# A change to a kernel

A Trainium2 kernel in raw Bass. Each change is traced through the code before it is run; then its result is given, and at the end why.

## The inputs

From the reference program:

~~~python
kernel_name = 'mk_sandwich_d1_jaxref_r8_a56e11'
_drawn_inputs = setup_inputs
def setup_inputs(seed: int=0):
    np.random.seed(seed)
    _w = jnp.asarray
    def _L0_attn_setup():
        import jax, jax.numpy as jnp
        import numpy as np
        DIM = 128
        BATCH = 4
        SEQ = 512
        key = jax.random.key(seed)
        ks = jax.random.split(key, 5)
        s = 1.0 / np.sqrt(DIM)
        x = jax.random.normal(ks[0], (BATCH, SEQ, DIM), dtype=jnp.float32)
        W_in = jax.random.uniform(ks[1], (DIM, DIM), jnp.float32, -s, s)
        b_in = jax.random.uniform(ks[2], (DIM,), jnp.float32, -s, s)
        W_out = jax.random.uniform(ks[3], (DIM, DIM), jnp.float32, -s, s)
        b_out = jax.random.uniform(ks[4], (DIM,), jnp.float32, -s, s)
        decay = jnp.float32(0.25)
        mix = jnp.float32(0.5)
        return {'x': x, 'W_in': W_in, 'b_in': b_in, 'W_out': W_out, 'b_out': b_out, 'decay': decay, 'mix': mix}
    _L0_attn_in = _L0_attn_setup()
    def _L0_ffn_setup():
        import jax, jax.numpy as jnp
        import numpy as np
        E = 8
        TOPK = 2
        D = 128
        F = 512
        B, S = (2, 64)
        def _gmm(x, W, expert_onehot):
            return jnp.einsum('te,td,edf->tf', expert_onehot, x, W)
        key = jax.random.key(seed)
        k1, k2, k3, k4, k5 = jax.random.split(key, 5)
        scale_d = 1.0 / np.sqrt(D)
        scale_f = 1.0 / np.sqrt(F)
        return {'inputs': jax.random.normal(k1, (B, S, D), jnp.float32), 'gate_kernel': jax.random.normal(k2, (D, E), jnp.float32) * scale_d, 'w0': jax.random.normal(k3, (E, D, F), jnp.float32) * scale_d, 'w1': jax.random.normal(k4, (E, D, F), jnp.float32) * scale_d, 'wo': jax.random.normal(k5, (E, F, D), jnp.float32) * scale_f}
    _L0_ffn_in = _L0_ffn_setup()
    _d = {'L0_attn_x': _L0_attn_in['x'], 'L0_attn_W_in': _L0_attn_in['W_in'], 'L0_attn_b_in': _L0_attn_in['b_in'], 'L0_attn_W_out': _L0_attn_in['W_out'], 'L0_attn_b_out': _L0_attn_in['b_out'], 'L0_attn_decay': _L0_attn_in['decay'], 'L0_attn_mix': _L0_attn_in['mix'], 'L0_ffn_gate_kernel': _L0_ffn_in['gate_kernel'], 'L0_ffn_w0': _L0_ffn_in['w0'], 'L0_ffn_w1': _L0_ffn_in['w1'], 'L0_ffn_wo': _L0_ffn_in['wo']}
    _x0 = _d['L0_attn_x']
    _d['L0_attn_x'] = jax.random.normal(jax.random.fold_in(jax.random.key(seed), 1), (8, 512, 128), dtype=_x0.dtype)
    del _x0
    return _d
def setup_inputs(seed=0):
    import zlib
    import numpy as np
    out = dict(_drawn_inputs(seed))
    spreads = {}
    factors = {}
    for name, (base, spread) in spreads.items():
        noise = np.random.default_rng([zlib.crc32(name.encode()), seed]).standard_normal(out[name].shape)
        drawn = base * np.exp(spread * noise) if base else spread * noise
        out[name] = jnp.asarray(drawn.astype(out[name].dtype))
    for name, factor in factors.items():
        out[name] = (out[name] * factor).astype(out[name].dtype)
    return out
~~~

## The kernel

This version passes the check below. Parts that the changes do not touch are left out, as marked.

~~~python
from contextlib import ExitStack
import concourse.bass as bass
from concourse import mybir
F32 = mybir.dt.float32
F32R = mybir.dt.float32r
BF16 = mybir.dt.bfloat16
I32 = mybir.dt.int32
U32 = mybir.dt.uint32
ALU = mybir.AluOpType
ACT = mybir.ActivationFunctionType
AX = mybir.AxisListType
P = 128
B, S, D = 8, 512, 128
E, F, K = 8, 512, 2
T = B * S
G = S // P
FC = F // P
EPS = 1e-5
REGION = T + P
ROW = D + 3
TILES = T * K // P + E - 1
SPARE = TILES - T * K // P
NO_PAIR = 2 * K * T
WCOLS = E * F
W_CHUNKS = WCOLS // D
BIAS_ROWS = 96
STEP = 8
# ... lines 28 to 34 stand in the diff
ROWS = 3
REST = 4
# ... lines 37 to 44 stand in the diff
    with ctx:
        def sb(name, shape, dt=F32):
            return ctx.enter_context(nc.sbuf_tensor("sb_" + name, shape, dt))
        def sem(name):
            return ctx.enter_context(nc.semaphore(name))
        def pair(name, shape, dt=F32):
# ... lines 51 to 54 left out
        w_raw = sb("w_raw", [P, 3 * WCOLS])
# ... lines 56 to 69 left out
        ones_f = sb("ones_f", [P, P])
# ... lines 71 to 81 left out
        tile_f = sb("tile_f", [P, LAST_TILES])
# ... lines 83 to 93 left out
        early = sb("early", [P, 12 * S])
# ... lines 95 to 103 left out
        onehot = pair("onehot", [P, K, G, E], BF16)
        taken = pair("taken", [P, G + 1, E], BF16)
        rank_f = pair("rank_f", [P, G, E])
        place4 = pair("place4_", [P, K, G, E])
        place = [sb(f"place{n}", [P, K, G], I32) for n in range(ROWS)]
# ... lines 109 to 126 stand in the diff
        tile_row_i = sb("tile_row_i", [P, TILES], I32)
        pad_start_i = sb("pad_start_i", [P, E], I32)
        taken_rows = sb("taken_rows", [P, RING, ROW])
        y_rows = [sb(f"y_rows{n}", [P, D]) for n in range(Y_SLOTS)]
# ... lines 131 to 133 left out
        y_pair = pair("y_pair", [P, PAIRS], I32)
        x_hi, x_lo = pair("x_hi", [P, P], F32R), pair("x_lo", [P, P], F32R)
        gatedT = pair("gatedT", [P, F])
# ... lines 137 to 152 stand in the diff
        bank = [ctx.enter_context(nc.psum_tensor(f"bank{n}", [P, 512], F32)) for n in range(8)]
        p_xeT, p_l1, p_l2, p_gatedT = bank[:4]
# ... lines 155 to 158 left out
        def p_second(b):
            return bank[5] if b == 1 else bank[7]
        def before_in(bank_of, b):
            return max([n for n in range(b) if bank_of(n) is bank_of(b)], default=-1)
        s_x = [sem(f"x_in{n}") for n in range(5)]
        s_small, s_bias_in = sem("small_in"), sem("bias_in")
        s_w_in = [sem("w0_in"), sem("w1_in"), sem("wo_in")]
        s_w_hi, s_w0_lo, s_w1_lo = sem("w_hi"), sem("w0_lo"), sem("w1_lo")
        s_pool_const, s_pool_step, s_const = sem("pool_const"), sem("pool_step"), sem("const")
        s_wT_ps, s_wT = sem("wT_ps"), sem("wT")
        s_apart = sem("waited_apart")
# ... lines 170 to 173 left out
        a = {n: sem("a_" + n) for n in names_a.split()}
        s_sent = [sem(f"rows_sent{n}") for n in range(ROWS)]
        rest = {n: sem("rest_" + n) for n in "stats mv sd rs nm".split()}
        s_spare, s_pads = sem("spare_rows"), sem("pads")
        s_b, s_table = sem("table_step"), sem("table")
        names_c = ("xeT_ps x_hi x_lo l1_ps l2_ps silu gated gatedT_ps gatedT y_ps y not_first y_pair "
                   "tanh signed y_weight")
# ... lines 181 to 189 stand in the diff
                eng.wait_ge(s, value)
        def wait_apart(eng, s, value):
            eng.wait_ge(s, value).then_inc(s_apart, 1)
        def sent_by(b):
            return 16 * K * G * (b // ROWS + 1)
        def tiles_of_phase(p):
            first = STEP * (p - 1)
            return range(first, first + STEP if p < PHASES else TILES)
# ... lines 198 to 206 left out
        def sums(n):
            return half_of_pairs(n // G, 0)[:, n % G, :]
# ... lines 209 to 213 left out
        def is_batch(b):
            return 0 <= b < B
        block = ctx.enter_context(nc.Block())
        @block.sync
        def _(sp):
            tokens = x_in.rearrange("b (j p) d -> p (b j) d", p=P)
            def load_x(n, first, end):
                sp.dma_start(x[:, first * G:end * G],
                             tokens[:, first * G:end * G]).then_inc(s_x[n], 16)
# ... lines 223 to 228 left out
            sp.dma_start(b_rows[:], b_out_in.rearrange("(o n) -> o n", o=1).broadcast_to(
                [BIAS_ROWS, D])).then_inc(s_bias_in, 16)
            load_x(1, 1, 2)
            load_x(2, 2, 3)
            sp.wait_ge(s_small, 16 * 6)
# ... lines 234 to 244 left out
            for p in range(1, PHASES + 1):
                if p == PHASES:
                    sp.wait_ge(a["count"], B)
# ... lines 248 to 252 left out
                sp.wait_ge(s_table, p)
                for b in range(max(0, p - ROWS + 1), p + 1):
                    sp.wait_ge(s_sent[b % ROWS], sent_by(b))
                if p == PHASES:
                    sp.wait_ge(s_pads, 16 * E)
                    sp.wait_ge(s_spare, 16 * SPARE)
                for t in tiles_of_phase(p):
                    wait(sp, c["y_pair"], (t - RING) // PAIRS + 1)
                    load_tile(t)
# ... lines 262 to 284 stand in the diff
            pool.memset(before_b[:], 1.0)
            pool.memset(ones_f[:], 1.0)
# ... lines 287 to 303 left out
            def late_power(k, late, b, mv, sd, rs):
                pool.wait_ge(a[f"mv{k}"], b + 1)
                pool.tensor_tensor(sd[:], mv[:, :, 1], eps[:].broadcast_to([P, G]),
                                   ALU.add).then_inc(a[f"late{k}"], 1)
# ... lines 308 to 343 left out
            def one_over_sd(g, first, end):
                pool.wait_ge(d["mv"], end)
                pool.tensor_tensor(
                    sd4[:, first * G:end * G], mv4[:, first * G:end * G, 1],
                    eps[:].broadcast_to([P, (end - first) * G]), ALU.add).then_inc(d["sd"], 1)
                pool.wait_ge(d["sd"], g + 1)
                pool.tensor_tensor(
                    rs4[:, first * G:end * G], sd4[:, first * G:end * G],
                    minus_half[:].broadcast_to([P, (end - first) * G]),
                    ALU.pow).then_inc(d["rs"], 1)
# ... lines 354 to 360 stand in the diff
                subtract_hi(pool, first, size // 2)
                subtract_hi(pool, first + size // 2, size // 2).then_inc(s_w0_lo, 1)
            for b in (0, 1):
                for n in range(K * G):
                    send_row(b, n)
# ... lines 366 to 382 stand in the diff
                act.dma_start(to[:], of.rearrange("(o n) -> o n", o=1).broadcast_to(
                    [P, 1])).then_inc(s_small, 16)
# ... lines 385 to 389 left out
            def root(k, b, mv, sd):
                act.wait_ge(a[f"mv{k}"], b + 1)
                act.activation(sd[b % 2][:], mv[b % 2][:, :, 1], ACT.Sqrt,
                               bias=eps[:]).then_inc(a[f"sd{k}"], 1)
            def rest_root():
                act.wait_ge(rest["mv"], 1)
                act.activation(rest_sd[:], rest_mv[:, :, 1], ACT.Sqrt,
                               bias=eps[:]).then_inc(rest["sd"], 1)
            def normalise1(b, first, end):
                rs, nm, at = rs1[b % 2], nm1[b % 2], 0
                if b >= REST:
                    rs, nm, at = rest_rs, rest_nm, (b - REST) * G
                if first == 0 and b < REST:
                    act.wait_ge(a["nm1"], b + 1)
                elif first == 0:
                    act.wait_ge(rest["nm"], 1)
                for j in range(first, end):
                    last = act.activation(xn1[b % 2][:, j, :], x_tile(b, j), ACT.Identity,
                                          scale=rs[:, at + j:at + j + 1],
                                          bias=nm[:, at + j:at + j + 1])
                if end == G:
                    last.then_inc(a["xn1"], 1)
            def shift(b):
# ... lines 413 to 415 left out
                act.activation(shifted[b % 2][:, 1:S], p_first(b)[:, 0:S - 1], ACT.Copy,
                               scale=one_minus_mix[:]).then_inc(a["shifted"], 1)
            def relu(b):
                act.wait_ge(a["hidden_ps"], b + 1)
                act.activation(hidden[b % 2], p_first(b)[:], ACT.Relu,
                               bias=b_in[:]).then_inc(a["hidden"], 1)
            def normalise3(b, first, end):
                n, to = b % 2, row[b % ROWS]
# ... lines 424 to 428 left out
                for j in range(first, end):
                    last = act.activation(to[:, j, 0:D], x_tile(b, j), ACT.Identity,
                                          scale=rs3[n][:, j:j + 1], bias=nm3[n][:, j:j + 1])
# ... lines 432 to 481 left out
            def take_y(t):
                if is_tile(t):
# ... lines 484 to 488 left out
                    act.activation(y_rows[t % Y_SLOTS][:], p_y[t % 2][:, 0:D], ACT.Copy,
                                   scale=y_weight[group % 2][:, t % PAIRS:t % PAIRS + 1]
                                   ).then_inc(c["y"], 1)
            def tanh_of_gaps(t):
                if not is_tile(t) or (t % PAIRS != PAIRS - 1 and t != TILES - 1):
                    return
                first, group = t - t % PAIRS, t // PAIRS
# ... lines 496 to 509 stand in the diff
            shift(0)
            root(1, 1, mv1, sd1)
# ... lines 512 to 546 left out
            for k, s, t in slots():
# ... lines 548 to 550 left out
                a_slot(k, s, 0)
                gate_curve(t - 1)
# ... lines 553 to 562 stand in the diff
            dve.memset(minus_half[:], -0.5)
            for n in range(2):
# ... lines 565 to 571 stand in the diff
                dve.wait_ge(s_pool_const, 1)
                dve.tensor_copy(expert_f[:], expert_i[:])
                dve.tensor_scalar(region_f[:], expert_i[:], float(REGION), None, ALU.mult)
# ... lines 575 to 577 left out
                dve.tensor_scalar(one_minus_mix[:], mix[:], -1.0, 1.0, ALU.mult,
                                  ALU.add).then_inc(s_const, 1)
# ... lines 580 to 584 left out
                dve.tensor_copy(w_outT[:], p_wT[:, D:2 * D]).then_inc(s_wT, 1)
            def split_bias():
# ... lines 587 to 589 left out
                dve.tensor_tensor(b_rest, b_rows[:], b_part[0][:],
                                  ALU.subtract).then_inc(s_const, 1)
# ... lines 592 to 594 left out
                dve.tensor_tensor(b_rest2, b_rest, b_part[1][:],
                                  ALU.subtract).then_inc(s_const, 1)
# ... lines 597 to 671 left out
            def add_nm2(b):
                if b == 0:
                    dve.wait_ge(a["nm2"], B)
                    dve.wait_ge(a["xn2"], B)
                dve.tensor_tensor(x[:, b * G:(b + 1) * G], x[:, b * G:(b + 1) * G],
                                  nm2[:, b * G:(b + 1) * G, None].broadcast_to([P, G, D]),
                                  ALU.add).then_inc(d["x1"], 1)
# ... lines 679 to 701 left out
            def choose(b):
# ... lines 703 to 707 left out
                dve.tensor_tensor(
                    onehot[n][:].rearrange("p k j e -> p (k j) e"),
                    expert_f[:, None, :].broadcast_to([P, K * G, E]),
                    choice_f[n][:].rearrange("p k j -> p (k j)")[:, :, None].broadcast_to(
                        [P, K * G, E]), ALU.is_equal).then_inc(a["onehot"], 1)
                dve.tensor_copy(row[b % ROWS][:, :, D + 1], choice_f[n][:, 0, :])
                dve.wait_ge(a["onehot"], b + 1)
                dve.tensor_tensor(taken[n][:, 0:G, :], onehot[n][:, 0], onehot[n][:, 1],
                                  ALU.add).then_inc(a["taken"], 1)
                dve.wait_ge(a["taken"], b + 1)
                with nc.allow_low_precision("whole numbers up to 32"):
                    dve.tensor_reduce(taken[1 - n][:, G, :],
                                      taken[n][:].rearrange("p j e -> p e j"), axis=AX.X,
                                      op=ALU.add).then_inc(a["total"], 1)
            def put(b):
                n = b % 2
                dve.wait_ge(a["rank_ps"], b + 1)
                dve.tensor_tensor(rank_f[n][:],
# ... lines 726 to 732 stand in the diff
                    dve.tensor_tensor(pad_start_i[:], p_second(b)[:, G * E:(G + 1) * E],
                                      region_f[:], ALU.add)
                dve.tensor_scalar(count_i[n][:], p_second(b)[:, G * E:(G + 1) * E],
                                  float(P - 1 if b == B - 1 else 0), None,
                                  ALU.add).then_inc(a["count"], 1)
# ... lines 738 to 743 left out
                with nc.allow_low_precision("whole numbers below 2 ** 24"):
                    dve.tensor_reduce(place[b % ROWS][:], place4[n][:], axis=AX.X,
                                      op=ALU.add).then_inc(a["place"], 1)
            steps = [0]
            def signal(ins):
                steps[0] += 1
                ins.then_inc(s_b, 1)
                return steps[0]
            done = {}
            def full_tiles(p):
                dve.wait_ge(a["count"], p + 1)
                done["tiles"] = signal(dve.tensor_scalar(
                    tiles_i[:], count_i[p % 2][:], P.bit_length() - 1, None,
                    ALU.arith_shift_right))
                dve.wait_ge(s_b, done["tiles"])
# ... lines 759 to 779 stand in the diff
                done["expert"] = signal(dve.tensor_reduce(
# ... lines 781 to 787 stand in the diff
                done["skipped"] = signal(dve.tensor_reduce(skipped[:, 0:n], past_skip[:, 0:n, 0:E],
                                                           axis=AX.X, op=ALU.add))
                dve.tensor_scalar(tile_chunk_i[:, tiles.start:tiles.stop],
                                  tile_expert[:, tiles.start:tiles.stop], float(E - 1),
                                  float(FC), ALU.min, ALU.mult)
            def rows_of_tiles(p):
                n, tiles = len(tiles_of_phase(p)), tiles_of_phase(p)
                dve.wait_ge(s_b, done["skipped"])
                dve.scalar_tensor_tensor(
                    out=tile_row_i[:, tiles.start:tiles.stop], in0=tile_f[:, 0:n],
# ... lines 798 to 870 stand in the diff
                    if n % 2 == 0:
                        dve.wait_ge(s_w_hi, W_SPLITS // 2 + n // 2 + 1)
                    last = subtract_hi(dve, start + n % 2 * size // 2, size // 2)
                if end == W_SPLITS:
                    last.then_inc(s_w1_lo, 1)
# ... lines 876 to 895 stand in the diff
                        put(2)
                    if table:
                        full_tiles(p)
                elif s == 0 and k == 0:
# ... lines 900 to 963 left out
            def pairs_of_tiles(t):
# ... lines 965 to 968 left out
                for old in range(first - 2 * PAIRS, first - PAIRS):
                    wait(dve, s_y_sent[old % Y_SLOTS], 16 * (old // Y_SLOTS + 1))
# ... lines 971 to 974 left out
                dve.tensor_tensor(y_pair[group % 2][:, 0:n], not_first[:, 0:n],
                                  taken_rows[:, ring:ring + n, D],
                                  ALU.add).then_inc(c["y_pair"], 1)
                dve.wait_ge(c["tanh"], group + 1)
                dve.scalar_tensor_tensor(
                    out=signed[:, 0:n], in0=not_first[:, 0:n], scalar=-0.5,
                    in1=tanh_gap[group % 2][:, 0:n], op0=ALU.add,
                    op1=ALU.mult).then_inc(c["signed"], 1)
                dve.wait_ge(c["signed"], group + 1)
                dve.tensor_scalar(y_weight[group % 2][:, 0:n], signed[:, 0:n], 0.5, None,
                                  ALU.add).then_inc(c["y_weight"], 1)
            def sum_pairs(g, b):
                dve.wait_ge(s_pairs_in[g], 16)
                dve.tensor_tensor(half_of_pairs(b, 0), half_of_pairs(b, 0), half_of_pairs(b, 1),
                                  ALU.add).then_inc(d["m"], 1)
            def stats_of(b):
                dve.wait_ge(d["m"], b + 1)
                for n in range(b * G, (b + 1) * G):
                    last = dve.bn_stats(stats4[:, n, :], sums(n))
                last.then_inc(d["stats"], 1)
            def aggregate(b):
                dve.wait_ge(d["stats"], b + 1)
# ... lines 997 to 1030 stand in the diff
            def start2(b):
                sums2(b)
# ... lines 1033 to 1089 left out
            for k, s, t in slots():
                rest_part(t)
                if k in ROUNDS:
                    a_slot(k, s, 0)
                times_gate_curve(t - 1)
# ... lines 1095 to 1139 stand in the diff
            pe.wait_ge(s_small, 16 * 6)
            pe.transpose(p_wT[:, 0:D], w_in, ident[:])
            pe.transpose(p_wT[:, D:2 * D], w_out, ident[:]).then_inc(s_wT_ps, 1)
            def turn1(b):
                pe.wait_ge(a["xn1"], b + 1)
                wait(pe, a["x1"], before_in(p_first, b) + 1)
# ... lines 1146 to 1167 left out
            def turn2(b):
                pe.wait_ge(a["xn2"], b + 1)
                wait(pe, a["count"], before_in(p_second, b) + 1)
# ... lines 1171 to 1319 left out
~~~

## The check

Each version is built for the chip and then run in the instruction-level simulator with its race detector on. The run must end, and the outputs must be finite and agree with the reference within bounds. A version can fail by a data race, a semaphore race, a deadlock, NaN or inf, wrong values, a read of memory that it has not written, or a refusal by the build. The simulator fills memory that was never written with NaN and refuses most reads of bytes that still belong to an earlier tile. The race detector takes semaphore waits and drains, with what follows from them, as order. Queue order serves between TensorE's matmuls and transposes, except in the row-tile case below; on another engine it does not order a compute instruction's write after an earlier compute instruction's read, whatever the distance. It also counts as data races, when nothing orders them, two engines on one PSUM bank and 32-partition quadrant, reads included; two matmuls from different row tiles of one tiling mode into one bank and quadrant; and two Pool instructions in which different Q7 cores both read or both write the same 16 partitions, the cores being counted from each operand's start partition. A wait on an engine's compute instruction covers its earlier compute instructions. Most reads of SBUF or PSUM bytes last written under another tensor's name are refused, padding included.

## Change 1, to the kernel above

~~~diff
--- before.py
+++ after.py
@@ -28,7 +28,9 @@
 PHASES = B - 1
 FULL_TILES = STEP * (PHASES - 1)
 LAST_TILES = TILES - FULL_TILES
-OLD_TILES = FULL_TILES + STEP + E - 1
+OLD5_TILES = FULL_TILES + STEP
+OLD6_TILES = FULL_TILES + STEP + E - 1
+CLASSES = 3
 ROUNDS = range(PHASES - 1)
 RING = 16
 Y_SLOTS = 4
@@ -37,8 +39,9 @@
 PAIRS = 4
 ROOT2, ROOT3 = 3, 3
 W_SPLITS = 8
-HERE, NORMED_HERE = 5, 6
-GROUPS = ((0, 1), (1, 3), (3, 5), (5, 7), (7, 8))
+LOADS = ((0, 2), (2, 4), (4, 6), (6, 7), (7, 8))
+ROOTS = ((0, 2), (2, 4), (4, 7), (7, 8))
+ADDED, NORMED = 2, 5
 def sandwich_kernel(nc, x_in, w_in_in, b_in_in, w_out_in, b_out_in, decay_in, mix_in,
                     gate_in, w0_in, w1_in, wo_in, out):
     ctx = ExitStack()
@@ -109,18 +112,18 @@
         count_i = pair("count_i", [P, E], I32)
         tiles_i = sb("tiles_i", [P, E], I32)
         full = sb("full", [P, E])
-        count6_i = sb("count6_i", [P, E], I32)
-        first17, last16, skip16 = (sb(n, [P, w]) for n, w in (
-            ("first17", 2 * E + 1), ("last16", 2 * E), ("skip16", 2 * E)))
-        avail16, ends16 = (sb(n, [P, 2 * E]) for n in ("avail16", "ends16"))
-        second_class = sb("second_class", [P, LAST_TILES])
+        count5_i, count6_i = (sb(n, [P, E], I32) for n in ("count5_i", "count6_i"))
+        firsts = sb("firsts", [P, CLASSES * E + 1])
+        lasts, skip, avail = (sb(n, [P, CLASSES * E]) for n in ("lasts", "skip", "avail"))
+        class_of = sb("class_of", [P, CLASSES - 1, LAST_TILES])
         used = sb("used", [P, E + 1])
-        avail = sb("avail", [P, E])
-        ends = sb("ends", [P, E + 1])
-        clipped = sb("clipped", [P, E + 1])
-        take = sb("take", [P, E])
-        skip = sb("skip", [P, E])
-        past, past_skip = (sb(n, [P, LAST_TILES, 2 * E]) for n in ("past", "past_skip"))
+        ends = sb("ends", [P, CLASSES * E + 1])
+        clipped = sb("clipped", [P, 2 * E + 1])
+        take = sb("take", [P, 2 * E])
+        past, past_skip = (sb(n, [P, STEP, 2 * E]) for n in ("past", "past_skip"))
+        last_past, last_past_skip = (
+            early[:, n * S:n * S + LAST_TILES * CLASSES * E].rearrange(
+                "p (t e) -> p t e", t=LAST_TILES) for n in (4, 6))
         skipped = sb("skipped", [P, LAST_TILES])
         tile_expert = sb("tile_expert", [P, TILES])
         tile_chunk_i = sb("tile_chunk_i", [P, TILES], I32)
@@ -137,16 +140,12 @@
         silu = [w_raw[:, n * F:(n + 1) * F] for n in (0, 1)]
         gated = [w_raw[:, n * F:(n + 1) * F] for n in (2, 3)]
         pair_cols = G * K * D
-        pairs_in = [w_raw[:, 4 * F + n * pair_cols:4 * F + (n + 1) * pair_cols] for n in range(5)]
-        pairs_in += [early[:, n * pair_cols:(n + 1) * pair_cols] for n in range(2)]
-        pairs_in += [w_raw[:, 4 * F + 5 * pair_cols:4 * F + 6 * pair_cols]]
         def pairs_of(first, end):
-            if first in (5, 6):
-                return early[:, (first - 5) * pair_cols:(end - 5) * pair_cols]
-            at = 4 * F + min(first, 5) * pair_cols
-            return w_raw[:, at:at + (end - first) * pair_cols]
+            if first >= 6:
+                return early[:, (first - 6) * pair_cols:(end - 6) * pair_cols]
+            return w_raw[:, 4 * F + first * pair_cols:4 * F + end * pair_cols]
         def half_of_pairs(b, k):
-            return pairs_in[b].rearrange("p (j k d) -> p j k d", k=K, d=D)[:, :, k, :]
+            return pairs_of(b, b + 1).rearrange("p (j k d) -> p j k d", k=K, d=D)[:, :, k, :]
         stats4 = sb("stats4", [P, B * G, 6])
         mv4 = sb("mv4", [P, B * G, 2])
         sd4, rs4, nm4 = (sb(n, [P, B * G]) for n in ("sd4", "rs4", "nm4"))
@@ -181,9 +180,9 @@
         c = {n: sem("c_" + n) for n in names_c.split()}
         s_rows_in = [sem(f"tile_in{n}") for n in range(RING)]
         s_y_sent = [sem(f"y_sent{n}") for n in range(Y_SLOTS)]
-        names_d = "out_end m stats mv sd rs nm normed normed_here normed_end out x1"
+        names_d = "m stats mv sd rs nm centred normed added here x1"
         d = {n: sem("d_" + n) for n in names_d.split()}
-        s_pairs_in = [sem(f"pairs_in{n}") for n in range(len(GROUPS))]
+        s_pairs_in = [sem(f"pairs_in{n}") for n in range(len(LOADS))]
         s_out = sem("out_written")
         def wait(eng, s, value):
             if value > 0:
@@ -262,23 +261,30 @@
             def wait_sent(tiles):
                 for n in range(Y_SLOTS):
                     sp.wait_ge(s_y_sent[n], 16 * len(range(n, tiles, Y_SLOTS)))
-            wait_sent(OLD_TILES)
             pairs = pair_rows[:].rearrange("(b p n) d -> p b (n d)", b=B, p=P)
-            for g, (first, end) in enumerate(GROUPS):
-                if end == B:
+            for g, (first, end) in enumerate(LOADS):
+                if g == 0:
+                    wait_sent(OLD5_TILES)
+                elif end == B - 1:
+                    wait_sent(OLD6_TILES)
+                elif end == B:
                     wait_sent(TILES)
                 sp.dma_start(pairs_of(first, end).rearrange("p (b n) -> p b n", b=end - first),
                              pairs[:, first:end]).then_inc(s_pairs_in[g], 16)
-            results = out.rearrange("b (j p) d -> p b j d", p=P)
-            for g, (first, end) in enumerate(GROUPS):
-                if end <= HERE:
-                    sp.wait_ge(d["out"], end)
-                else:
-                    sp.wait_ge(d["out_end"], end - HERE)
-                sp.dma_start(results[:, first:end],
-                             x[:, first * G:end * G].rearrange("p (b j) d -> p b j d", j=G)
-                             ).then_inc(s_out, 16)
-            sp.wait_ge(s_out, 16 * len(GROUPS))
+            results = out.rearrange("b (j p) d -> p (b j) d", p=P)
+            def store(first, end):
+                sp.dma_start(results[:, first:end], x[:, first:end]).then_inc(s_out, 16)
+            sp.wait_ge(d["here"], 2)
+            store(ADDED * G, 4 * G)
+            sp.wait_ge(d["added"], ADDED)
+            store(0, ADDED * G)
+            sp.wait_ge(d["here"], 5)
+            store(4 * G, 7 * G)
+            sp.wait_ge(d["here"], 6)
+            store(7 * G, 7 * G + 2)
+            sp.wait_ge(d["here"], 7)
+            store(7 * G + 2, 8 * G)
+            sp.wait_ge(s_out, 16 * 5)
         @block.gpsimd
         def _(pool):
             pool.memset(ident[:], 0.0)
@@ -354,7 +360,7 @@
             def add_normed(b):
                 pool.wait_ge(d["normed"], b + 1)
                 pool.tensor_tensor(x[:, b * G:(b + 1) * G], x[:, b * G:(b + 1) * G],
-                                   half_of_pairs(b, 0), ALU.add).then_inc(d["out"], 1)
+                                   half_of_pairs(b, 0), ALU.add).then_inc(d["added"], 1)
             for n in range(W_SPLITS // 2):
                 pool.wait_ge(s_w_hi, n + 1)
                 first, size = w_split(n)
@@ -366,17 +372,15 @@
             for k, s, t in slots():
                 a_slot(k, s)
                 send_y(t - 4)
-                if t == OLD_TILES + 7:
-                    one_over_sd(0, *GROUPS[0])
-            one_over_sd(1, *GROUPS[1])
-            add_normed(0)
-            one_over_sd(2, *GROUPS[2])
+                if t == OLD5_TILES + 9:
+                    one_over_sd(0, *ROOTS[0])
+                elif t == OLD5_TILES + 13:
+                    one_over_sd(1, *ROOTS[1])
+                elif t == OLD5_TILES + 14:
+                    add_normed(0)
+            one_over_sd(2, *ROOTS[2])
             add_normed(1)
-            add_normed(2)
-            one_over_sd(3, *GROUPS[3])
-            add_normed(3)
-            one_over_sd(4, *GROUPS[4])
-            add_normed(4)
+            one_over_sd(3, *ROOTS[3])
         @block.scalar
         def _(act):
             for to, of in ((decay, decay_in), (mix, mix_in)):
@@ -496,14 +500,12 @@
                 n, ring = t + 1 - first, first % RING
                 act.activation(tanh_gap[group % 2][:, 0:n], taken_rows[:, ring:ring + n, D + 2],
                                ACT.Tanh, scale=0.5).then_inc(c["tanh"], 1)
-            def normalise4(g, b):
-                act.wait_ge(d["nm"], g + 1)
-                for n in range(b * G, (b + 1) * G):
-                    last = act.activation(sums(n), sums(n), ACT.Identity,
-                                          scale=rs4[:, n:n + 1], bias=nm4[:, n:n + 1])
-                    if b == B - 1:
-                        last.then_inc(d["normed_end"], 1)
-                if b < B - 1:
+            def normalise4(g, n):
+                if n % G == 0:
+                    act.wait_ge(d["nm"], g + 1)
+                last = act.activation(sums(n), sums(n), ACT.Identity, scale=rs4[:, n:n + 1],
+                                      bias=nm4[:, n:n + 1])
+                if n % G == G - 1:
                     last.then_inc(d["normed"], 1)
             root(1, 0, mv1, sd1)
             normalise1(0, 0, G)
@@ -553,10 +555,11 @@
                 a_slot(k, s, 1)
                 gated_turned(t - 2)
                 a_slot(k, s, 2)
-            for g, (first, end) in enumerate(GROUPS):
-                for b in range(first, end):
-                    if b != NORMED_HERE:
-                        normalise4(g, b)
+                if OLD5_TILES + 11 <= t < OLD5_TILES + 17:
+                    normalise4(0, t - OLD5_TILES - 11)
+            for g, (first, end) in enumerate(ROOTS):
+                for n in range(max(first * G, 6), min(end, NORMED) * G):
+                    normalise4(g, n)
         @block.vector
         def _(dve):
             dve.memset(eps[:], EPS)
@@ -565,7 +568,7 @@
                 dve.memset(shifted[n][:, 0:1], 0.0)
             dve.memset(b_parts[:], 0.0)
             dve.memset(used[:], 0.0)
-            dve.memset(first17[:], 0.0)
+            dve.memset(firsts[:], 0.0)
             dve.memset(ends[:], 0.0)
             dve.memset(taken[0][:, G, :], 0.0).then_inc(s_const, 1)
             def constants():
@@ -726,7 +729,10 @@
                                   p_second(b)[:, 0:G * E].rearrange("p (j e) -> p j e", j=G),
                                   region_f[:, None, :].broadcast_to([P, G, E]),
                                   ALU.add).then_inc(a["rank"], 1)
-                if b == B - 2:
+                if b == B - 3:
+                    dve.tensor_scalar(count5_i[:], p_second(b)[:, G * E:(G + 1) * E],
+                                      float(P - 1), None, ALU.add)
+                elif b == B - 2:
                     dve.tensor_scalar(count6_i[:], p_second(b)[:, G * E:(G + 1) * E],
                                       float(P - 1), None, ALU.add)
                 elif b == B - 1:
@@ -759,21 +765,21 @@
                 done["full"] = signal(dve.tensor_scalar(full[:], tiles_i[:], float(P), None,
                                                         ALU.mult))
                 dve.wait_ge(s_b, done["full"])
-                done["avail"] = signal(dve.tensor_tensor(avail[:], full[:], used[:, 0:E],
+                done["avail"] = signal(dve.tensor_tensor(avail[:, 0:E], full[:], used[:, 0:E],
                                                          ALU.subtract))
             def expert_ends(p):
                 dve.wait_ge(s_b, done["avail"])
                 done["ends"] = signal(dve.tensor_tensor_scan(
-                    ends[:, 1:], ones_f[:, 0:E], avail[:], 0.0, ALU.mult, ALU.add))
+                    ends[:, 1:E + 1], ones_f[:, 0:E], avail[:, 0:E], 0.0, ALU.mult, ALU.add))
             def experts_past(p):
                 n = len(tiles_of_phase(p))
                 done["skip"] = signal(dve.scalar_tensor_tensor(
-                    out=skip[:], in0=used[:, 1:], scalar=float(REGION), in1=full[:], op0=ALU.add,
+                    out=skip[:, 0:E], in0=used[:, 1:], scalar=float(REGION), in1=full[:], op0=ALU.add,
                     op1=ALU.subtract))
                 dve.wait_ge(s_b, done["ends"])
                 done["past"] = signal(dve.tensor_tensor(
                     past[:, 0:n, 0:E], tile_f[:, 0:n, None].broadcast_to([P, n, E]),
-                    ends[:, None, 1:].broadcast_to([P, n, E]), ALU.is_ge))
+                    ends[:, None, 1:E + 1].broadcast_to([P, n, E]), ALU.is_ge))
             def experts_of_tiles(p):
                 n, tiles = len(tiles_of_phase(p)), tiles_of_phase(p)
                 dve.wait_ge(s_b, done["past"])
@@ -781,7 +787,7 @@
                     tile_expert[:, tiles.start:tiles.stop], past[:, 0:n, 0:E], axis=AX.X, op=ALU.add))
                 done["past_skip"] = signal(dve.tensor_tensor(
                     past_skip[:, 0:n, 0:E], past[:, 0:n, 0:E],
-                    skip[:, None, :].broadcast_to([P, n, E]), ALU.mult))
+                    skip[:, None, 0:E].broadcast_to([P, n, E]), ALU.mult))
             def rows_skipped(p):
                 n, tiles = len(tiles_of_phase(p)), tiles_of_phase(p)
                 dve.wait_ge(s_b, done["past_skip"])
@@ -798,73 +804,103 @@
                     scalar=used[:, 0:1], in1=skipped[:, 0:n], op0=ALU.add,
                     op1=ALU.add).then_inc(s_table, 1)
             def use_tiles(p):
-                done["clipped"] = signal(dve.tensor_scalar(clipped[:], ends[:], float(STEP * P),
-                                                           None, ALU.min))
+                n = 2 * E if p == PHASES - 1 else E
+                done["clipped"] = signal(dve.tensor_scalar(
+                    clipped[:, 0:n + 1], ends[:, 0:n + 1], float(STEP * P), None, ALU.min))
                 dve.wait_ge(s_b, done["clipped"])
-                done["take"] = signal(dve.tensor_tensor(take[:], clipped[:, 1:], clipped[:, 0:E],
-                                                        ALU.subtract))
-                dve.wait_ge(s_b, done["take"])
-                done["used"] = signal(dve.tensor_tensor(used[:, 0:E], used[:, 0:E], take[:],
-                                                        ALU.add))
-            def last_old():
-                dve.wait_ge(a["count"], B - 1)
+                done["take"] = signal(dve.tensor_tensor(take[:, 0:n], clipped[:, 1:n + 1],
+                                                        clipped[:, 0:n], ALU.subtract))
+                for first in range(0, n, E):
+                    dve.wait_ge(s_b, done["used" if first else "take"])
+                    done["used"] = signal(dve.tensor_tensor(
+                        used[:, 0:E], used[:, 0:E], take[:, first:first + E], ALU.add))
+            def class_ends6():
+                dve.wait_ge(a["count"], PHASES)
+                dve.tensor_scalar(tiles_i[:], count_i[(PHASES - 1) % 2][:], P.bit_length() - 1,
+                                  None, ALU.arith_shift_right)
                 done["tiles"] = signal(dve.tensor_scalar(
-                    tiles_i[:], count6_i[:], P.bit_length() - 1, None, ALU.arith_shift_right))
+                    count5_i[:], count5_i[:], P.bit_length() - 1, None, ALU.arith_shift_right))
                 dve.wait_ge(s_b, done["tiles"])
-                dve.tensor_scalar(first17[:, E:2 * E], tiles_i[:], float(P), None, ALU.mult)
-                dve.tensor_scalar(last16[:, 0:E], tiles_i[:], float(P), None, ALU.mult)
+                dve.tensor_scalar(lasts[:, E:2 * E], tiles_i[:], float(P), None, ALU.mult)
+                done["full"] = signal(dve.tensor_scalar(full[:], count5_i[:], float(P), None,
+                                                        ALU.mult))
+                dve.wait_ge(s_b, done["full"])
+                dve.tensor_tensor(lasts[:, 0:E], full[:], lasts[:, E:2 * E], ALU.min)
+                dve.tensor_tensor(firsts[:, E:2 * E], full[:], lasts[:, E:2 * E], ALU.min)
                 dve.wait_ge(s_b, done["used"])
-                done["old"] = signal(dve.tensor_copy(first17[:, 0:E], used[:, 0:E]))
-            def last_new():
+                done["firsts"] = signal(dve.tensor_copy(firsts[:, 0:E], used[:, 0:E]))
+            def class_ends7():
+                dve.wait_ge(s_b, done["used"])
+                done["tiles"] = signal(dve.tensor_scalar(
+                    count6_i[:], count6_i[:], P.bit_length() - 1, None, ALU.arith_shift_right))
+                dve.tensor_tensor(lasts[:, 0:E], full[:], used[:, 0:E], ALU.max)
+                dve.tensor_tensor(firsts[:, E:2 * E], full[:], used[:, 0:E], ALU.max)
+                dve.tensor_copy(firsts[:, 0:E], used[:, 0:E])
+                dve.wait_ge(s_b, done["tiles"])
+                dve.tensor_scalar(firsts[:, 2 * E:3 * E], count6_i[:], float(P), None, ALU.mult)
+                done["firsts"] = signal(dve.tensor_scalar(lasts[:, E:2 * E], count6_i[:], float(P),
+                                                          None, ALU.mult))
+            def last_ends7():
                 dve.wait_ge(a["count"], B)
-                dve.wait_ge(s_b, done["old"])
                 done["tiles"] = signal(dve.tensor_scalar(
                     tiles_i[:], count_i[(B - 1) % 2][:], P.bit_length() - 1, None,
                     ALU.arith_shift_right))
                 dve.wait_ge(s_b, done["tiles"])
-                done["last"] = signal(dve.tensor_scalar(last16[:, E:], tiles_i[:], float(P), None,
-                                                        ALU.mult))
-                dve.wait_ge(s_b, done["last"])
-                done["avail"] = signal(dve.tensor_tensor(avail16[:], last16[:],
-                                                         first17[:, 0:2 * E], ALU.subtract))
+                done["firsts"] = signal(dve.tensor_scalar(lasts[:, 2 * E:], tiles_i[:], float(P),
+                                                          None, ALU.mult))
+            def class_stretches(classes):
+                n = classes * E
+                dve.wait_ge(s_b, done["firsts"])
+                done["avail"] = signal(dve.tensor_tensor(avail[:, 0:n], lasts[:, 0:n],
+                                                         firsts[:, 0:n], ALU.subtract))
                 done["skip"] = signal(dve.scalar_tensor_tensor(
-                    out=skip16[:], in0=first17[:, 1:], scalar=float(REGION), in1=last16[:],
-                    op0=ALU.add, op1=ALU.subtract))
-            def last_ends():
+                    out=skip[:, 0:n], in0=firsts[:, 1:n + 1], scalar=float(REGION),
+                    in1=lasts[:, 0:n], op0=ALU.add, op1=ALU.subtract))
+                dve.wait_ge(s_b, done["avail"])
+                done["ends"] = signal(dve.tensor_tensor_scan(
+                    ends[:, 1:n + 1], ones_f[:, 0:n], avail[:, 0:n], 0.0, ALU.mult, ALU.add))
                 dve.wait_ge(s_b, done["skip"])
                 done["skip"] = signal(dve.tensor_scalar(
-                    skip16[:, E - 1:E], skip16[:, E - 1:E], float(-E * REGION), None, ALU.add))
-                done["ends"] = signal(dve.tensor_tensor_scan(
-                    ends16[:], ones_f[:, 0:2 * E], avail16[:], 0.0, ALU.mult, ALU.add))
-            def last_past():
-                dve.wait_ge(s_b, done["ends"])
+                    skip[:, E - 1:n - 1:E], skip[:, E - 1:n - 1:E], float(-E * REGION), None,
+                    ALU.add))
+            def class_past(classes, over, over_skip):
+                n, tiles = classes * E, over.shape[1]
+                dve.wait_ge(s_b, done["skip"])
                 done["past"] = signal(dve.tensor_tensor(
-                    past[:], tile_f[:, :, None].broadcast_to([P, LAST_TILES, 2 * E]),
-                    ends16[:, None, :].broadcast_to([P, LAST_TILES, 2 * E]), ALU.is_ge))
+                    over, tile_f[:, 0:tiles, None].broadcast_to([P, tiles, n]),
+                    ends[:, None, 1:n + 1].broadcast_to([P, tiles, n]), ALU.is_ge))
+            def class_skipped(p, classes, over, over_skip):
+                n, tiles = classes * E, over.shape[1]
+                to = tile_expert[:, tiles_of_phase(p).start:tiles_of_phase(p).stop]
                 dve.wait_ge(s_b, done["past"])
-                done["class"] = signal(dve.tensor_reduce(
-                    tile_expert[:, FULL_TILES:], past[:], axis=AX.X, op=ALU.add))
-            def last_skipped():
                 done["past_skip"] = signal(dve.tensor_tensor(
-                    past_skip[:], past[:],
-                    skip16[:, None, :].broadcast_to([P, LAST_TILES, 2 * E]), ALU.mult))
-                dve.wait_ge(s_b, done["past_skip"])
-                done["skipped"] = signal(dve.tensor_reduce(skipped[:], past_skip[:], axis=AX.X,
-                                                           op=ALU.add))
-            def last_experts():
-                done["second"] = signal(dve.tensor_scalar(
-                    second_class[:], tile_expert[:, FULL_TILES:], float(E), float(-E), ALU.is_ge,
-                    ALU.mult))
-                dve.wait_ge(s_b, done["second"])
-                done["expert"] = signal(dve.tensor_tensor(
-                    tile_expert[:, FULL_TILES:], tile_expert[:, FULL_TILES:], second_class[:],
-                    ALU.add))
+                    over_skip, over, skip[:, None, 0:n].broadcast_to([P, tiles, n]), ALU.mult))
+                done["class"] = signal(dve.tensor_reduce(to, over, axis=AX.X, op=ALU.add))
+            def class_rows(p, classes, over_skip):
+                tiles = over_skip.shape[1]
+                to = tile_expert[:, tiles_of_phase(p).start:tiles_of_phase(p).stop]
+                done["skipped"] = signal(dve.tensor_reduce(skipped[:, 0:tiles], over_skip,
+                                                           axis=AX.X, op=ALU.add))
+                dve.wait_ge(s_b, done["class"])
+                for n in range(classes - 1):
+                    done["class"] = signal(dve.tensor_scalar(
+                        class_of[:, n, 0:tiles], to, float((n + 1) * E), float(-E), ALU.is_ge,
+                        ALU.mult))
+            def class_experts(p, classes, tiles):
+                start, stop = tiles_of_phase(p).start, tiles_of_phase(p).stop
+                to = tile_expert[:, start:stop]
+                dve.wait_ge(s_b, done["class"])
+                for n in range(classes - 1):
+                    if n:
+                        dve.wait_ge(s_b, done["expert"])
+                    done["expert"] = signal(dve.tensor_tensor(to, to, class_of[:, n, 0:tiles],
+                                                              ALU.add))
                 dve.wait_ge(s_b, done["expert"])
-                dve.tensor_scalar(tile_chunk_i[:, FULL_TILES:], tile_expert[:, FULL_TILES:],
-                                  float(E - 1), float(FC), ALU.min, ALU.mult)
+                dve.tensor_scalar(tile_chunk_i[:, start:stop], to, float(E - 1), float(FC),
+                                  ALU.min, ALU.mult)
                 dve.scalar_tensor_tensor(
-                    out=tile_row_i[:, FULL_TILES:], in0=tile_f[:], scalar=first17[:, 0:1],
-                    in1=skipped[:], op0=ALU.add, op1=ALU.add).then_inc(s_table, 1)
+                    out=tile_row_i[:, start:stop], in0=tile_f[:, 0:tiles], scalar=firsts[:, 0:1],
+                    in1=skipped[:, 0:tiles], op0=ALU.add, op1=ALU.add).then_inc(s_table, 1)
             def split_rest(first, end):
                 for n in range(first, end):
                     start, size = w_split(W_SPLITS // 2 + n // 2)
@@ -876,20 +912,37 @@
             def a_slot(k, s, part):
                 b1, b2, p = k + 4, k + 3, k + 2
                 has1, has2 = is_batch(b1), is_batch(b2)
-                table = 1 <= p < PHASES
-                if p == PHASES:
+                table = 1 <= p < PHASES - 1
+                if p == PHASES - 1:
                     if s == 0 and part == 0:
-                        last_old()
+                        class_ends6()
+                    elif s == 1 and part == 1:
+                        class_stretches(2)
+                    elif s == 2 and part == 0:
+                        class_past(2, past[:], past_skip[:])
+                    elif s == 2:
+                        class_skipped(p, 2, past[:], past_skip[:])
+                    elif s == 3 and part == 1:
+                        class_rows(p, 2, past_skip[:])
+                    elif s == 4 and part == 0:
+                        class_experts(p, 2, STEP)
+                    elif s == 5 and part == 0:
+                        use_tiles(p)
+                    elif s == 5:
+                        class_ends7()
+                elif p == PHASES:
+                    if s == 0 and part == 0:
+                        last_ends7()
                     elif s == 0:
-                        last_new()
+                        class_stretches(3)
                     elif s == 1 and part == 0:
-                        last_ends()
+                        class_past(3, last_past, last_past_skip)
                     elif s == 1:
-                        last_past()
+                        class_skipped(p, 3, last_past, last_past_skip)
                     elif s == 2 and part == 0:
-                        last_skipped()
+                        class_rows(p, 3, last_past_skip)
                     elif s == 2:
-                        last_experts()
+                        class_experts(p, 3, LAST_TILES)
                     return
                 if s == 0 and part == 0:
                     if k == 0:
@@ -997,34 +1050,30 @@
                 for n in range(b * G, (b + 1) * G):
                     last = dve.bn_aggr(mv4[:, n, :], stats4[:, n, :])
                 last.then_inc(d["mv"], 1)
-            def offset(g):
-                first, end = GROUPS[g]
+            def offset(g, end):
+                first = ROOTS[g][0]
                 dve.wait_ge(d["rs"], g + 1)
                 dve.scalar_tensor_tensor(out=nm4[:, first * G:end * G],
                                          in0=mv4[:, first * G:end * G, 0], scalar=-1.0,
                                          in1=rs4[:, first * G:end * G], op0=ALU.mult,
                                          op1=ALU.mult).then_inc(d["nm"], 1)
-            def normalise4(g, b):
-                dve.wait_ge(d["nm"], g + 1)
-                for n in range(b * G, (b + 1) * G):
-                    last = dve.tensor_scalar(sums(n), sums(n), rs4[:, n:n + 1], nm4[:, n:n + 1],
-                                             ALU.mult, ALU.add)
-                last.then_inc(d["normed_here"], 1)
             def add_normed(b):
-                if b == NORMED_HERE:
-                    dve.wait_ge(d["normed_here"], 1)
-                else:
-                    dve.wait_ge(d["normed"], b + 1)
+                dve.wait_ge(d["normed"], b + 1)
                 dve.tensor_tensor(x[:, b * G:(b + 1) * G], x[:, b * G:(b + 1) * G],
-                                  half_of_pairs(b, 0), ALU.add).then_inc(d["out_end"], 1)
-            def add_last():
-                for j in range(0, G, 2):
-                    dve.wait_ge(d["normed_end"], j + 2)
-                    last = dve.tensor_tensor(
-                        x[:, (B - 1) * G + j:(B - 1) * G + j + 2],
-                        x[:, (B - 1) * G + j:(B - 1) * G + j + 2],
-                        half_of_pairs(B - 1, 0)[:, j:j + 2], ALU.add)
-                last.then_inc(d["out_end"], 1)
+                                  half_of_pairs(b, 0), ALU.add).then_inc(d["here"], 1)
+            def centre(b):
+                dve.wait_ge(d["mv"], b + 1)
+                dve.tensor_tensor(half_of_pairs(b, 0), half_of_pairs(b, 0),
+                                  mv4[:, b * G:(b + 1) * G, 0:1].broadcast_to([P, G, D]),
+                                  ALU.subtract).then_inc(d["centred"], 1)
+            def add_scaled(g, b, first, end):
+                dve.wait_ge(d["centred"], b - NORMED + 1)
+                dve.wait_ge(d["rs"], g + 1)
+                for n in range(b * G + first, b * G + end):
+                    last = dve.scalar_tensor_tensor(
+                        out=x[:, n, :], in0=sums(n), scalar=rs4[:, n:n + 1], in1=x[:, n, :],
+                        op0=ALU.mult, op1=ALU.add)
+                last.then_inc(d["here"], 1)
             def start1(b):
                 sums1(b)
                 mean_var(1, b, mv1, stats1)
@@ -1095,45 +1144,55 @@
                 pairs_of_tiles(t)
                 if k in ROUNDS:
                     a_slot(k, s, 1)
-                if t == OLD_TILES + 5:
+                after = t - OLD5_TILES
+                if after == 6:
                     sum_pairs(0, 0)
-                elif t == OLD_TILES + 6:
+                    sum_pairs(0, 1)
+                elif after == 7:
                     stats_of(0)
+                elif after == 8:
+                    stats_of(1)
                     aggregate(0)
-                elif t == OLD_TILES + 7:
-                    sum_pairs(1, 1)
+                    aggregate(1)
+                elif after == 9:
                     sum_pairs(1, 2)
-                elif t == OLD_TILES + 8:
-                    stats_of(1)
-                    offset(0)
-                if t >= FULL_TILES + 4 and t % 2 == 0 and is_batch((t - FULL_TILES) // 2 - 2):
-                    add_nm2((t - FULL_TILES) // 2 - 2)
-            stats_of(2)
-            aggregate(1)
-            aggregate(2)
-            sum_pairs(2, 3)
-            sum_pairs(2, 4)
-            stats_of(3)
-            stats_of(4)
-            offset(1)
-            aggregate(3)
+                    sum_pairs(1, 3)
+                elif after == 10:
+                    stats_of(2)
+                    offset(0, 2)
+                elif after == 11:
+                    stats_of(3)
+                elif after == 12:
+                    aggregate(2)
+                    aggregate(3)
+                    sum_pairs(2, 4)
+                elif after == 13:
+                    sum_pairs(2, 5)
+                    stats_of(4)
+                elif after == 14:
+                    offset(1, 4)
+                if t >= FULL_TILES - 4 and is_batch(t - FULL_TILES + 4):
+                    add_nm2(t - FULL_TILES + 4)
+            stats_of(5)
             aggregate(4)
-            sum_pairs(3, 5)
+            aggregate(5)
             sum_pairs(3, 6)
-            stats_of(5)
             stats_of(6)
-            offset(2)
-            aggregate(5)
             aggregate(6)
+            centre(5)
+            centre(6)
+            add_normed(2)
+            add_normed(3)
+            offset(2, NORMED)
+            add_scaled(2, 5, 0, G)
+            add_scaled(2, 6, 0, G)
             sum_pairs(4, 7)
             stats_of(7)
-            offset(3)
             aggregate(7)
-            normalise4(3, 6)
-            offset(4)
-            add_normed(5)
-            add_normed(6)
-            add_last()
+            add_normed(4)
+            centre(7)
+            add_scaled(3, 7, 0, 2)
+            add_scaled(3, 7, 2, G)
         @block.tensor
         def _(pe):
             pe.wait_ge(s_pool_const, 1)
~~~

### Trace

1. Hunks in order.
- Constants: `OLD5_TILES`=56, `OLD6_TILES`=63, `CLASSES`=3; `LOADS` has 5 groups, `ROOTS` has 4.
- Buffers: `firsts`[25], `lasts`/`skip`/`avail`[24], `class_of`, `ends`[25], `clipped`[17], `take`[16]. `past` shrinks to [8,16], and `last_past*` are views of `early`.
- `pairs_of`: batches 0–5 sit in `w_raw`, 6–7 in `early`.
- Semaphores: `centred`, `added` and `here` replace the `out*` and `normed_*` ones.
- SP: three load thresholds and five stores.
- Pool, ACT, DVE tails: square roots, normalisation and sums are regrouped.
- DVE tables: `put` adds `count5_i`. Phases 6 and 7 go through the `class_*` functions.
- `add_nm2` starts at t=44 instead of 52.

2. Sizes. T=4096, TILES=71, FULL_TILES=48, LAST_TILES=23. `pair_cols`=1024. Batches 0–5 take `w_raw` columns 2048–8191 of 12288. Batches 6–7 take `early` 0–2047. `last_past` is 23*24=552 columns, 2048–2599, and `last_past_skip` is 3072–3623 of 6144. These ranges are disjoint. `past` and `past_skip` shrink, so space is not in question. The other views of `early` are left out; the table work there follows `a["count"]` ≥ 8.

3. Do the thresholds hold? Batches 0–5 give at most 48+7=55 ceiling tiles. In phase 6, class 0 is bounded by `min(ceil5, floor6)`. If it fills all 8 tiles, batch 5 ends by tile 55. If class 1 takes some, at most one tile per expert remains, so 48+8=56. `wait_sent(OLD5_TILES)` fits. For batch 6, 56+7=63 fits.

4. Row arithmetic. `skip[:, E-1:n-1:E]` is column 7 for two classes, and 7 and 15 for three. Adding `-E*REGION` to the built-in `+REGION` moves expert 7 back to expert 0. For phase 7, `firsts[:,24]` stays 0 from the memset, so tiles past the end land in the spare region. Classes 8–15 lose 8, 16–23 lose 16, and 24 becomes 8 and is clipped to 7. The values are right.

5. `use_tiles(6)`: n=16, `clipped` 17 wide. The first addition waits on `take`; the second waits on the new `done["used"]`. `class_ends7` waits on `done["used"]` before overwriting `firsts`, which also covers the earlier `tile_row_i` read. These writes after reads are ordered.

6. `class_ends6`: `done["full"]` covers both `lasts[:, E:2E]` and `full`. `count_i[0]` is batch 6's buffer. `class_stretches` waits on `firsts`, `avail`, then `skip`; `class_past` waits on the second `skip`, which is later than `ends`. The chain is complete so far.

7. `class_skipped` waits on `past`, then issues `past_skip = tensor_tensor(over_skip, ...)` and `class = tensor_reduce(to, over)`. `class_rows` begins with `tensor_reduce(skipped[:, 0:tiles], over_skip, ...)`. Only after that comes `dve.wait_ge(s_b, done["class"])`. The old `last_skipped` had `dve.wait_ge(s_b, done["past_skip"])` before its reduce, and that line is removed. Does anything else cover this read of a fresh write?

8. In phase 7, `class_skipped` runs at s=1, part 1, and `class_rows` at s=2, part 0. With t=8k+s (`slots` is left out), that is t=41 and t=42. Between them stand `add_nm2`, inactive below 44, the `after` cases, inactive, and `rest_part(42)`, whose body is left out. `times_gate_curve` and `pairs_of_tiles` of slot 41 bracket or precede the write, and those of slot 42 come after the read. No printed wait on `s_b` or on a later DVE instruction stands between write and read. In phase 6 the gap is s=2 part 1 to s=3 part 1, with more instructions, including `times_gate_curve` and `pairs_of_tiles`.

9. Does queue order help? The Trainium skill's VectorE page says the DRAIN does not make a same-engine read after write safe, and that a semaphore or one intervening DVE op removed the stale read in measurement. Here the `class` reduce intervenes, so silicon would probably return good data. The check takes semaphore waits and drains as order, and the intervening reduce is neither. Stale values are therefore unlikely, while an unordered pair is likely to be reported.

10. Remaining phase 7 steps. `class_of` reads `to` after the `class` wait. `class_experts` waits on the last `class`, and the in-place additions are separated by `expert` waits. The final read of `skipped` is covered by `expert`.

11. Tail counts. `mv` reaches 2, 4, 7, 8 for the four roots. `nm` reaches 1, 2, 3 from `offset(0,2)`, `offset(1,4)`, `offset(2,5)`. ACT normalises n=0..5 at t=67..72, then 6,7, 8–15 and 16–19, so `normed` reaches 5. `here` goes 1 (batch 2), 2 (3), 3 (5), 4 (6), 5 (4), 6 and 7 (halves of 7). SP's waits 2, 5, 6, 7 match each stored range, and `s_out` reaches 80.

12. Deadlock? Pool at t=70 waits for `normed` 1, from ACT's own t=70. ACT waits for `nm` 1, from DVE's t=66, which waits for Pool's root at t=65, which waits for `mv` 2 from t=64. DVE at t=70 needs Pool's t=69 root and `mv` 4 of t=68. SP's last tile load needs `y_pair` 14, tiles up to 55, before the first pair load. No cycle appears.

13. Tail data. `centre(b)` waits on `mv` b+1, later than the `bn_stats` reads. `add_scaled` waits `centred` 1, 2, 3 and `rs` 3 or 4. `add_nm2(7)` at t=51 comes after tiles of phase 7, whose load waited for batch 7's sent rows, so moving it leaves `normalise3`'s read ordered. The operands are SBUF, with a [P,1] scalar where needed.

14. Weighing. Arithmetic, counts and the regrouped tail hold. The one open place is the reduce of `over_skip` in `class_rows`, which lost its `past_skip` wait and stands just before the `class` wait that would have covered it. An unseen wait in `rest_part` or a tolerance for distance could close it; the printed lines do not. The forecast is a data race on `last_past_skip` or `past_skip`.

Verdict before the run: it fails with a data race (chance of passing: 42 in 100).

### Result

The version failed with a data race.

~~~text
RaceCondition: Single-core race (core 0)
READ(sb_early) without proper synchronization with prior op WRITE(sb_early) which is DVE instruction #690, but this READ is only synchronized with DVE instructions through #688.
Prior Instruction I-3939 : DVE TensorTensor wait:S[table_step]>=86 out=[dt.float32@sb_early_set+3072:[[6144, 128], [1, 552]]] in=[dt.float32@sb_early_set+2048:[[6144, 128], [1, 552]], dt.float32@sb_skip_set:[[24, 128], [0, 23], [1, 24]]] op=AluOpType.mult  update:S[table_step]++1
Current Instruction I-3943 : DVE TensorReduce out=[dt.float32@sb_skipped_set:[[23, 128], [1, 23]]] in=[dt.float32@sb_early_set+3072:[[6144, 128], [24, 23], [1, 24]]] op=AluOpType.add axis=AxisListType.X  update:S[table_step]++1
~~~

## Trying a fix

Step 7 found it: DVE #690, I-3939, is the `past_skip` multiply writing `early` from column 3072, and I-3943 is the `skipped` reduce of `class_rows`, synchronized only through #688. Restoring the `past_skip` wait before that reduce repairs phases 6 and 7 alike.

~~~diff
--- before.py
+++ after.py
@@ -880,4 +880,5 @@
                 tiles = over_skip.shape[1]
                 to = tile_expert[:, tiles_of_phase(p).start:tiles_of_phase(p).stop]
+                dve.wait_ge(s_b, done["past_skip"])
                 done["skipped"] = signal(dve.tensor_reduce(skipped[:, 0:tiles], over_skip,
                                                            axis=AX.X, op=ALU.add))
~~~

The multiply's own signal takes `table_step` from 86 to 87, and the reduce now waits for that value, so the reported pair is ordered. The awaited multiply stands earlier in the same queue, and no count or buffer changes, so no deadlock is added. The remaining risk is a later fault in the regrouped tail that the first report hid; its printed waits and counts agree, so passing is likelier. Chance of passing: 77 in 100.

The patched version passed the check.

The run confirms that ordering the multiply before the reduce clears the report, and that no second fault lay behind it in this check; no chip ran it. The patch cures the fault and gives up only that the reduce may start before the multiply has completed. The wait could equally stand at the end of `class_skipped`. "repairs phases 6 and 7 alike" is too strong: a missing order was shown in phase 7 only.

## Why change 1 failed

The rule comes from the check's text: on DVE, order comes from waits and drains, not from the queue. Before the change, the `past_skip` wait in `last_skipped` protected the phase 7 pair.

The Trainium skill's VectorE page says the DRAIN does not make a same-engine read after write safe, but that one intervening DVE op removed the stale read in measurement. The `class` reduce always intervenes here, so by that measurement likely only the checker objects; no chip was run.

The trace in hindsight. The forecast was right. Step 7 decided it by noting that the `past_skip` wait was removed and that the `class` wait stands behind the reduce. Step 8 placed the pair in phase 7 while `slots` and the body of `rest_part` are left out, so its slot numbers rest on unseen lines; the message confirms the buffer. The result settles step 14's doubt: no unseen wait covers the phase 7 pair, and distance earned no tolerance. The phase 6 pair on `past_skip` was covered, likely by a later own-engine wait in `pairs_of_tiles`; the wait in `class_rows` serves both. The patched version keeps the regrouped tail of steps 11 to 13 unchanged and passes, which agrees with their findings.

To carry over. When a DVE chain is split into helpers or reordered, check that before each read of a fresh write there stands a wait or a drain from which the write's completion follows, such as a wait on the signal of the writing instruction or of a later one on DVE. A wait one line later, or another DVE instruction in between, does not satisfy this check.
